# A change to a kernel

A Trainium2 kernel in raw Bass. Each change is traced through the code before it is run; then its result is given, and at the end why.

## The inputs

The reference program's inputs, by name, type and shape:

~~~text
x: float32 [4096, 128]
adj: float32 [4096, 4096]
L0_gnn_x2: float32 [4096, 128]
L0_gnn_eps1: float32 [1]
L0_gnn_eps2: float32 [1]
L0_gnn_W1: float32 [3, 128, 128]
L0_gnn_b1: float32 [3, 128]
L0_gnn_W2: float32 [3, 128, 128]
L0_gnn_b2: float32 [3, 128]
L0_gnn_Wm: float32 [128, 256]
L0_gnn_bm: float32 [128]
L1_gnn_W: float32 [128, 128]
L1_gnn_b: float32 [128]
~~~

## The kernel

This version passes the check below. Parts that the changes do not touch are left out, as marked.

~~~python
from contextlib import ExitStack
import concourse.bass as bass
from concourse import mybir
F32 = mybir.dt.float32
F32R = mybir.dt.float32r
ALU = mybir.AluOpType
ACT = mybir.ActivationFunctionType
AX = mybir.AxisListType
P = 128
LN_EPS = 1e-5
LAYERS = 3
CHUNKS = 8
LAG = 2
def groups1(c):
    return [2 * ((c // 2 + i // 2) % (CHUNKS // 2)) + i % 2 for i in range(CHUNKS)]
TILES1, UNITS1 = [], []
for c in range(CHUNKS):
    for i, q in enumerate(groups1(c)):
        TILES1.append((c, i, c, q))
        if i % 2 == 1:
            UNITS1.append((c, q // 2, len(TILES1) - 1))
        if i == 5 and c % 2 == 1 and c > LAG:
            TILES1.append((c, None, c - 1, c - LAG))
            UNITS1.append((c - 1, (c - LAG) // 2, len(TILES1) - 1))
TILES = len(TILES1)
END1 = [1 + max(n for n in range(TILES) if TILES1[n][0] == c) for c in range(CHUNKS)]
UNIT_OF1 = [min(U for U in range(len(UNITS1)) if n <= UNITS1[U][2]) for n in range(TILES)]
def groups2(c):
    return range(c // 2 * 2, CHUNKS)
ORDER = [0, 1, 2, 7, 4, 6, 5, 3]
TILES2 = ([(c, q) for c in (0, 1) for q in range(6)] + [(2, 2), (2, 3)] + [(c, q) for c in (0, 1) for q in (6, 7)]
          + [(2, q) for q in range(4, 8)] + [(c, q) for c in ORDER[3:] for q in groups2(c)])
M = len(TILES2)
FIRST = [min(m for m in range(M) if TILES2[m][0] == c) for c in ORDER]
LAST = [max(m for m in range(M) if TILES2[m][0] == c) for c in ORDER]
UNITS2 = []
UNIT_OF = []
for c, q in TILES2:
    if not UNITS2 or UNITS2[-1] != (c, q // 2):
        UNITS2.append((c, q // 2))
    UNIT_OF.append(len(UNITS2) - 1)
LAST_OF_UNIT = [max(m for m in range(M) if UNIT_OF[m] == n) for n in range(len(UNITS2))]
PLAIN = [1, 4, 7]
SPLIT = [q not in PLAIN for _, q in TILES2]
FIRST_OF_GROUP = {q: min(m for m in range(M) if TILES2[m][1] == q) for q in range(CHUNKS)}
TAKE_AT = [LAST[j] + 2 for j in range(CHUNKS)]
NORM_AT, TRANSPOSE_AT = [], []
for j in range(CHUNKS):
    TRANSPOSE_AT.append(max(TAKE_AT[j], NORM_AT[-1] - 3 if j else 0))
    NORM_AT.append(max(LAST[j] + 6, NORM_AT[-1] + 3 if j else 0))
NORM_END_AT = [m + 3 for m in NORM_AT]
STORE_AT = [m + 1 for m in NORM_END_AT]
POSTS_END = STORE_AT[-1] + 1
LOAD_Y_AT = [6, 8, 14, 17] + [STORE_AT[j] + 2 for j in range(CHUNKS - 4)]
STAY = CHUNKS - 2
BACK = [j for j in range(CHUNKS) if LAG <= ORDER[j] < STAY]
LOAD_PART_AT = [2, 8, 9] + [FIRST[BACK[i]] + 2 for i in range(len(BACK) - 3)]
BANK2 = [0, 1, 4, 3, 0, 2, 1, 4]
BEFORE = [max([i for i in range(j) if BANK2[i] == BANK2[j]], default=None) for j in range(CHUNKS)]
assert all(BANK2[ORDER.index(c)] == 2 + c % 2 for c in range(STAY, CHUNKS))
def program(nc, x, adj, x2, eps1, eps2, W1, b1, W2, b2, Wm, bm, W, b, out, y_dram, part_dram):
    N, D = x.shape
    G = 16
    CH = N // (32 * G)
    TB = 4
    UN = CH // 2
    UC = N // UN // 4
# ... lines 68 to 73 left out
    with ExitStack() as ctx:
        def sb(name, shape, dt=F32, c=ctx):
            return c.enter_context(nc.sbuf_tensor(name, shape, dt))
        def sem(name):
            return ctx.enter_context(nc.semaphore(name))
        Sh = sb("S_hi", [P, CH, TB, D], F32R)
        Sl = sb("S_lo", [P, CH, TB, D], F32R)
        S32 = sb("S_plain", [P, 2, TB, D])
        with ExitStack() as same:
            hid_hi = sb("hidden_hi", [P, 2, TB * P], F32R, same)
        hid = sb("hidden", [P, 2, TB * P])
        WT_hi = sb("mlp_T_hi", [P, 2 * LAYERS, P], F32R)
        WT = sb("weights_T", [P, 3, P])
        ident_r = sb("ident", [P, P], F32R)
# ... lines 88 to 105 left out
        R = sb("A_rows", [P, 2, G, UC])
        T = sb("A_cols", [P, T1, TB, G, 32])
        H = sb("A_hi", [P, 2, TB, G * 32], F32R)
        L = sb("A_lo", [P, 2, TB, G * 32], F32R)
        with ExitStack() as first:
            WT_lo = sb("mlp_T_lo", [P, 2 * LAYERS, P], F32R, first)
            hid_lo = sb("hidden_lo", [P, 2, TB * P], F32R, first)
            sb("pad", [P, 2 * P], F32, first)
# ... lines 114 to 120 left out
        yz_a = sb("y_z_a", [P, 2, TB, D])
        S32_late = sb("S_plain_late", [P, TB, D])
        part_in0 = sb("part_in0", [P, TB * P])
        L2 = sb("A_lo_2", [P, TB, G * 32], F32R)
        yz_b = sb("y_z_b", [P, 2, TB, D])
        part_in1 = sb("part_in1", [P, TB * P])
        part_in2 = sb("part_in2", [P, TB * P])
        R2 = sb("A_rows_2", [P, G, UC])
        T2 = sb("A_cols_2", [P, 2, TB, G, 32])
        ident = ident_r[:].bitcast(F32)
        yt = S32[:, 1].rearrange("p b d -> p (b d)")
        z_last = hid[:, 1].rearrange("p (b d) -> p b d", b=TB)
        yt_last = hid[:, 0]
        plain_S = dict(zip(PLAIN, (S32[:, 1], S32_late[:], S32[:, 0])))
        part_in = [part_in1, part_in0, part_in2]
        PI = len(part_in)
        yz = [yz_a[:, 0], yz_a[:, 1], yz_b[:, 0], yz_b[:, 1]]
        YZ = len(yz)
        r0, h0 = len(UNITS1) % 2, TILES % 2
        R_slot = [R[:, r0], R[:, 1 - r0], R2[:]]
        T_slot = [T[:, (TILES + i) % T1] for i in range(T1)] + [T2[:, 0], T2[:, 1], T_late[:]]
        H_slot = [H[:, h0], H[:, 1 - h0], H2[:]]
        L_slot = [L[:, h0], L[:, 1 - h0], L2[:]]
        SLOTS, RS, TS = len(H_slot), len(R_slot), len(T_slot)
        bank = [ctx.enter_context(nc.psum_tensor(f"bank{i}", [P, 512], F32)) for i in range(8)]
        acc, acc_S, hidp, V, U = bank[0:2], bank[2:4], bank[4:6], bank[6], bank[7]
        rows_in1 = [sem(f"rows_in1_{i}") for i in range(2)]
        first_in, first_t = sem("first_in"), sem("first_t")
        rows_in2 = [sem(f"rows_in2_{i}") for i in range(RS)]
        x_in = [[sem(f"x{t + 1}_in{v}") for v in range(UN)] for t in range(2)]
        weights_in = sem("weights_in")
# ... lines 152 to 155 left out
        wt_done, wt_ready, wt_low = sem("wt_done"), sem("wt_ready"), sem("wt_low")
        t_done, deg_half = sem("t_done"), sem("deg_half")
        h_done, l_done = sem("h_done"), sem("l_done")
        h_used, l_used, t_used = sem("h_used"), sem("l_used"), sem("t_used")
        acc1_done = sem("acc1_done")
        hid_val, hid_ready, hid_low, hid_done = sem("hid_val"), sem("hid_ready"), sem("hid_low"), sem("hid_done")
        deg_cols, deg_summed = sem("deg_cols"), sem("deg_summed")
        merged = sem("merged")
        norm_step, pow_done, y_done = sem("norm_step"), sem("pow_done"), sem("y_done")
        yt_done, yt_ready, support = sem("yt_done"), sem("yt_ready"), sem("support")
        s_step, sh_done, sl_done, yp_done = sem("s_step"), sem("sh_done"), sem("sl_done"), sem("yp_done")
        y_stored, plain_ready = sem("y_stored"), sem("plain_ready")
        part_taken, part_stored, part_used = sem("part_taken"), sem("part_stored"), sem("part_used")
        part_back = [sem(f"part_back{i}") for i in range(PI)]
        prod_ready, prod_t = sem("prod_ready"), sem("prod_t")
        y_back = [sem(f"y_back{i}") for i in range(YZ)]
        norm2_step, pow2_done, out_ready = sem("norm2_step"), sem("pow2_done"), sem("out_ready")
        stored = [sem(f"stored{i}") for i in range(YZ)]
        LOW_AT, LOW2_AT = (2, 3, 4), (1, 3, 4)
        HID = 2 * (LAYERS + 1)
        WT_PARTS = [(0, 4), (4, 6)]
        NORM, SSTEP, NORM2 = 11, 2, 5
        wT_bank = acc_S
        x_stage_buf = [hid[:].rearrange("p t (s d) -> p (t s) d", d=D),
                       S32[:].rearrange("p t s d -> p (t s) d")]
        t_late = T_late[:].rearrange("p t g i -> p (t g i)").rearrange("p (t s d) -> p t s d", t=2, d=D)
        stage = [x_stage_buf, [t_late[:, 0], t_late[:, 1]], x_stage_buf, x_stage_buf]
        w_stage = hid[:].rearrange("p t (s d) -> p (t s) d", d=D)
        w_last = S32[:, 0, 0, :]
        biases = S32[0:2 * LAYERS, 0, 1, :]
        def split_no(m):
            return sum(SPLIT[:m])
        def slot_free(eng, m, used):
            s = split_no(m)
            if s < 2:
                eng.wait_ge(used, TILES - 1 + s)
            elif s < SLOTS:
                eng.wait_ge(l_used, TILES)
            else:
                eng.wait_ge(used, TILES + s - SLOTS + 1)
        def tile_used(eng, m):
            if SPLIT[m]:
                eng.wait_ge(l_used, TILES + split_no(m) + 1)
            else:
                eng.wait_ge(t_used, m + 1 - split_no(m))
        def sums_before(n):
            return sum(i is not None for _, i, _, _ in TILES1[:n])
        def unit_free1(eng, unit):
            last = UNITS1[unit][2]
            if TILES1[last][1] is None:
                eng.wait_ge(t_done, last + 1)
            else:
                eng.wait_ge(deg_half, sums_before(last + 1))
        block = ctx.enter_context(nc.Block())
        @block.sync
        def _(sp):
            def load_rows(dst, c, v, signal):
                for a in range(4):
                    sp.dma_start(dst[32 * a:32 * a + 32], A_v[c // 2, c % 2, v, a]).then_inc(signal, 16)
            def load_rows1(n):
                load_rows(R[:, n % 2], UNITS1[n][0], UNITS1[n][1], rows_in1[n % 2])
            def load_x(v, ts=(0, 1)):
                for t in ts:
                    for a in range(4):
                        sp.dma_start(stage[v][t][32 * a:32 * a + 32], x_stage[t][v, a]).then_inc(x_in[t][v], 16)
            def load_weights():
                for t, w in enumerate((W1, W2)):
                    sp.dma_start(w_stage[:, 3 * t:3 * t + 3, :], w.rearrange("l e d -> e l d")).then_inc(weights_in, 16)
                sp.dma_start(w_stage[:, 6:8, :], Wm.rearrange("e (s d) -> e s d", s=2)).then_inc(weights_in, 16)
                sp.dma_start(w_last, W).then_inc(weights_in, 16)
                for t, bias in enumerate((b1, b2)):
                    sp.dma_start(biases[LAYERS * t:LAYERS * t + LAYERS], bias).then_inc(weights_in, 16)
            load_x(0, [0])
            for half in range(2):
                for a in range(4):
                    sp.dma_start(R[32 * a:32 * a + 32, 0, 8 * half:8 * half + 8],
                                 A_v[0, 0, 0, a][:, 8 * half:8 * half + 8]).then_inc(first_in if half == 0 else rows_in1[0], 16)
            load_x(0, [1])
            load_rows1(1)
# ... lines 235 to 250 left out
            for n, (c, v) in enumerate(UNITS2):
                if n < 2:
                    unit_free1(sp, len(UNITS1) - 2 + n)
                elif n < RS:
                    sp.wait_ge(l_used, TILES)
                else:
                    sp.wait_ge(t_done, TILES + LAST_OF_UNIT[n - RS] + 1)
                load_rows(R_slot[n % RS], c, v, rows_in2[n % RS])
        @block.gpsimd
        def _(pool):
# ... lines 261 to 266 left out
            for s in range(-3, 4):
                nc.gpsimd.affine_select(out=quad_sum[:], in_=quad_sum[:], compare_op=ALU.not_equal, fill=1.0,
                                        base=32 * s, pattern=[[-1, P]], channel_multiplier=1).then_inc(masks, 1)
                pool.wait_ge(masks, 8 + s)
            def low(dst, t, hi):
                return nc.gpsimd.tensor_tensor(dst.rearrange("p t n -> p (t n)"),
                                               t.rearrange("p t g i -> p (t g i)"),
                                               hi.rearrange("p t n -> p (t n)").bitcast(F32), ALU.subtract)
            def powers(pc):
                pool.wait_ge(norm_step, NORM * pc + NORM - 1)
                nc.gpsimd.tensor_tensor(rstd[:], var_eps[:], minus_half[:], ALU.pow).then_inc(pow_done, 1)
                nc.gpsimd.tensor_tensor(deg_pow[:], deg[:], minus_half[:], ALU.pow).then_inc(pow_done, 1)
            for n, (c, i, _, _) in enumerate(TILES1):
                pool.wait_ge(h_done, n + 1)
                if n >= 2:
                    pool.wait_ge(l_used, n - 1)
                low(L[:, n % 2], T[:, n % T1], H[:, n % 2]).then_inc(l_done, 1)
                if i == 5 and c > 0:
                    powers(c - 1)
            def powers2(j):
                pool.wait_ge(norm2_step, NORM2 * j + NORM2)
                nc.gpsimd.tensor_tensor(rstd[:], var_eps[:], minus_half[:], ALU.pow).then_inc(pow2_done, 1)
            for m in range(POSTS_END):
                if m < M and SPLIT[m]:
                    s = split_no(m)
                    pool.wait_ge(h_done, TILES + s + 1)
                    slot_free(pool, m, l_used)
                    low(L_slot[s % SLOTS], T_slot[m % TS], H_slot[s % SLOTS]).then_inc(l_done, 1)
                if m == 8:
                    powers(CH - 1)
                if m in NORM_AT:
                    powers2(NORM_AT.index(m))
        @block.scalar
        def _(act):
            nc_act = nc.scalar
            def load_consts():
                act.dma_start(bm_row[:], bm.rearrange("(o d) -> o d", o=1).to_broadcast([P, D])).then_inc(consts_in, 16)
                act.dma_start(b_row[:], b.rearrange("(o d) -> o d", o=1).to_broadcast([P, D])).then_inc(consts_in, 16)
                for t, e in enumerate((eps1, eps2)):
                    act.dma_start(ax_scale[:, t:t + 1], e.rearrange("(o d) -> o d", o=1).to_broadcast([P, 1])).then_inc(consts_in, 16)
            def x_high(v, t):
                act.wait_ge(x_in[t][v], 64)
                dst = Xh[t][:, 2 * v:2 * v + 2].rearrange("p h b d -> p b h d")
                nc_act.activation(dst, stage[v][t].rearrange("p (b h) d -> p b h d", h=2), ACT.Copy).then_inc(xh_done, 1)
            def high(dst, t):
                return nc_act.activation(dst.rearrange("p t n -> p (t n)"), t.rearrange("p t g i -> p (t g i)"), ACT.Copy)
            def take_ax(pc, t):
                if t == 0:
                    act.wait_ge(acc1_done, pc + 1)
                    if pc == 0:
                        act.wait_ge(scale_ready, 1)
                    else:
                        act.wait_ge(hid_ready, HID * pc)
                else:
                    act.wait_ge(l_used, END1[pc])
                nc_act.activation(hidp[t][:], acc[t][:], ACT.Copy, scale=ax_scale[:, t:t + 1]).then_inc(hid_val, 1)
            def hid_high(pc, layer):
                if layer == 0 and pc == 0:
                    act.wait_ge(wt_done, 1)
                elif layer == 0:
                    act.wait_ge(merged, pc)
                for t in range(2):
                    act.wait_ge(hid_val, 2 * LAYERS * pc + 2 * layer + t + 1)
                    nc_act.activation(hid_hi[:, t], hidp[t][:], ACT.Copy).then_inc(hid_ready, 1)
            def take_part(pc):
                act.wait_ge(l_used, END1[pc // 2 * 2 + 1])
                act.wait_ge(support, pc // 2 * 2 + 1)
                if pc > LAG:
                    act.wait_ge(part_stored, 16 * (pc - LAG))
                nc_act.activation(yt, acc_S[pc % 2][:], ACT.Copy).then_inc(part_taken, 1)
            def store_part(pc):
                act.wait_ge(part_taken, pc - LAG + 1)
                act.dma_start(part_dram[pc], yt).then_inc(part_stored, 16)
            def relu(pc, layer):
                for t in range(2):
                    act.wait_ge(hid_done, 2 * LAYERS * pc + 2 * layer + t + 1)
                    i = LAYERS * t + layer
                    if layer < LAYERS - 1:
                        nc_act.activation(hidp[t][:], hidp[t][:], ACT.Relu, bias=bT[:, i:i + 1]).then_inc(hid_val, 1)
                    else:
                        nc_act.activation(hid[:, t].rearrange("p (b a i) -> p a b i", a=4, b=TB),
                                          hidp[t][:].rearrange("p (a b i) -> p a b i", a=4, b=TB),
                                          ACT.Relu, bias=bT[:, i:i + 1]).then_inc(hid_ready, 1)
                if layer < LAYERS - 1:
                    hid_high(pc, layer + 1)
            def take_yt(pc, dst):
                act.wait_ge(yt_done, pc + 1)
                if pc > 0:
                    act.wait_ge(support, pc)
                if pc % 2 == 1 and LAG <= pc < STAY:
                    act.wait_ge(part_stored, 16 * (pc - LAG + 1))
                nc_act.activation(dst, U[:], ACT.Copy).then_inc(yt_ready, 1)
            def s_high(pc):
                act.wait_ge(s_step, SSTEP * pc + 2)
                nc_act.activation(Sh[:, pc], V[:].rearrange("p (b d) -> p b d", b=TB), ACT.Copy).then_inc(sh_done, 1)
            def store_y(pc, src):
                act.wait_ge(yp_done, pc + 1)
                for a in range(4):
                    act.dma_start(y_v[pc // 2, pc % 2, a], src[32 * a:32 * a + 32]).then_inc(y_stored, 16)
            for n, (c, i, _, _) in enumerate(TILES1):
# ... lines 367 to 370 left out
                if n == 0:
                    for half in range(2):
                        act.wait_ge(t_done if half else first_t, 1)
                        rows = slice(8 * half, 8 * half + 8)
                        last = nc_act.activation(H[:, 0].rearrange("p t (g i) -> p t g i", g=G)[:, :, rows],
                                                 T[:, 0, :, rows], ACT.Copy)
                    last.then_inc(h_done, 1)
                else:
                    act.wait_ge(t_done, n + 1)
                    if n >= 2:
                        act.wait_ge(h_used, n - 1)
                        act.wait_ge(l_done, n - 1)
                    high(H[:, n % 2], T[:, n % T1]).then_inc(h_done, 1)
                if c == 0:
                    if i % 2 == 0:
# ... lines 386 to 389 left out
                if i == 0:
                    take_ax(pc, 0)
                    take_ax(pc, 1)
                    hid_high(pc, 0)
                    if c == 1:
                        for k, (first, end) in enumerate(WT_PARTS):
                            nc_act.activation(WT_hi[:, first:end].rearrange("p s d -> p (s d)"),
                                              wT_bank[k][:, 0:P * (end - first)], ACT.Copy).then_inc(wt_ready, 1)
                        nc_act.activation(WT[:, 0:2].rearrange("p s d -> p (s d)"), wT_bank[1][:, 2 * P:], ACT.Copy).then_inc(wt_ready, 1)
                        nc_act.activation(WT[:, 2], V[:, 0:P], ACT.Copy).then_inc(wt_ready, 1)
                        nc_act.activation(bT[:], V[:, P:P + 2 * LAYERS], ACT.Copy).then_inc(wt_ready, 1)
                        act.wait_ge(wt_ready, 5)
                    if parts:
                        take_part(c - 2)
                if i == 1:
                    if pc > 0:
                        s_high(pc - 1)
                    if parts:
                        store_part(c - 2)
                if i in (2, 3, 4):
                    relu(pc, i - 2)
                if i == 3 and parts:
                    take_part(c - 1)
                if i == 4:
                    if parts:
                        store_part(c - 1)
                    if pc > 0:
                        store_y(pc - 1, S32[:, 0])
                if i == 7:
                    take_yt(pc, yt)
            def take_prod(j):
                tile_used(act, LAST[j])
                if j == 0:
                    act.wait_ge(support, CH)
                elif j == 1:
                    act.wait_ge(y_stored, 64 * CH)
                else:
                    act.wait_ge(prod_t, j - 1)
                nc_act.activation(hid[:, j % 2].rearrange("p (b a i) -> p a b i", a=4, b=TB),
                                  bank[BANK2[j]][:].rearrange("p (a b i) -> p a b i", a=4, b=TB), ACT.Copy).then_inc(prod_ready, 1)
            def load_y(j):
                k = ORDER[j]
                if j < YZ:
                    act.wait_ge(l_used, TILES)
                else:
                    act.wait_ge(stored[j % YZ], 64 * (j // YZ))
                act.wait_ge(y_stored, 64 * k + 64)
                for a in range(4):
                    act.dma_start(yz[j % YZ][32 * a:32 * a + 32], y_v[k // 2, k % 2, a]).then_inc(y_back[j % YZ], 16)
            def load_part(i):
                if i == 0:
                    act.wait_ge(l_used, TILES)
                elif i < PI:
                    act.wait_ge(norm_step, NORM * CH - 5)
                else:
                    act.wait_ge(part_used, i - PI + 1)
                act.wait_ge(part_stored, 16 * (ORDER[BACK[i]] - LAG + 1))
                act.dma_start(part_in[i % PI][:], part_dram[ORDER[BACK[i]]]).then_inc(part_back[i % PI], 16)
            def store_out(j):
                k = ORDER[j]
                act.wait_ge(out_ready, j + 1)
                for a in range(4):
                    act.dma_start(out_v[k // 2, k % 2, a], yz[j % YZ][32 * a:32 * a + 32]).then_inc(stored[j % YZ], 16)
            for m in range(POSTS_END):
                if m < M and SPLIT[m]:
                    act.wait_ge(t_done, TILES + m + 1)
                    slot_free(act, m, h_used)
                    slot_free(act, m, l_done)
                    high(H_slot[split_no(m) % SLOTS], T_slot[m % TS]).then_inc(h_done, 1)
                if m == 0:
                    take_ax(CH - 1, 0)
                    take_ax(CH - 1, 1)
                    hid_high(CH - 1, 0)
                if m == 2:
                    s_high(CH - 2)
                    relu(CH - 1, 0)
                if m == 3:
                    relu(CH - 1, 1)
                    store_y(CH - 2, S32[:, 0])
                if m == 5:
                    relu(CH - 1, 2)
                if m == 10:
                    take_yt(CH - 1, yt_last)
                if m == 13:
                    s_high(CH - 1)
                if m == 15:
                    store_y(CH - 1, z_last)
                for j in range(CHUNKS):
                    if m == TAKE_AT[j]:
# ... lines 479 to 489 left out
        def _(dve):
            def transpose_tile(dst, half, src):
                return nc.vector.transpose(dst, src.rearrange("p g (b h j) -> p h b g j", h=2, j=32)[:, half])
            def x_low(v, t):
                dve.wait_ge(xh_done, 2 * v + t + 1)
                hi = Xh[t][:, 2 * v:2 * v + 2].rearrange("p h b d -> p b h d").bitcast(F32)
                lo = Xl[t][:, 2 * v:2 * v + 2].rearrange("p h b d -> p b h d")
                nc.vector.tensor_tensor(lo, stage[v][t].rearrange("p (b h) d -> p b h d", h=2), hi,
                                        ALU.subtract).then_inc(xl_done, 1)
            def hid_low_part(pc, layer):
                for t in range(2):
                    dve.wait_ge(hid_ready, HID * pc + 2 * layer + t + 1)
                    nc.vector.tensor_tensor(hid_lo[:, t], hidp[t][:], hid_hi[:, t].bitcast(F32),
                                            ALU.subtract).then_inc(hid_low, 1)
            def steps(signal, base):
                count = [0]
                def step(ins):
                    count[0] += 1
                    ins.then_inc(signal, 1)
                    dve.wait_ge(signal, base + count[0])
                return step
            def moments_of(z, step):
                for i in range(TB):
                    last = nc.vector.bn_stats(stats[:, i], z[:, i])
                step(last)
                even, odd = stats[:, :, 0:3], stats[:, :, 3:6]
                nc.vector.tensor_tensor(mean[:], even[:, :, 1], odd[:, :, 1], ALU.add)
                nc.vector.tensor_tensor(mean_diff[:], even[:, :, 1], odd[:, :, 1], ALU.subtract)
                step(nc.vector.tensor_tensor(var_eps[:], even[:, :, 2], odd[:, :, 2], ALU.add))
                nc.vector.tensor_scalar(mean[:], mean[:], 0.5, None, ALU.mult)
                nc.vector.tensor_tensor(mean_diff[:], mean_diff[:], mean_diff[:], ALU.mult)
                step(nc.vector.tensor_scalar(var_eps[:], var_eps[:], 1.0 / D, LN_EPS, ALU.mult, ALU.add))
                step(nc.vector.scalar_tensor_tensor(var_eps[:], mean_diff[:], 0.25, var_eps[:], ALU.mult, ALU.add))
            def norm1(pc, z):
                step = steps(norm_step, NORM * pc)
                dve.wait_ge(deg_summed, pc + 1)
                for a in range(4):
                    last = nc.vector.tensor_scalar(deg[32 * a:32 * a + 32], U[32 * a:32 * a + 32, 4 * a:4 * a + 4],
                                                   1.0, None, ALU.add)
                step(last)
                step(nc.vector.tensor_scalar(deg_zero[:], deg[:], 0.0, None, ALU.is_equal))
                step(nc.vector.tensor_tensor(deg[:], deg[:], deg_zero[:], ALU.add))
                dve.wait_ge(merged, pc + 1)
                if pc > 0:
                    dve.wait_ge(y_stored, 64 * pc)
                step(nc.vector.tensor_tensor(z, V[:].rearrange("p (b d) -> p b d", b=TB),
                                             bm_row[:].unsqueeze(1).to_broadcast([P, TB, D]), ALU.add))
                step(nc.vector.tensor_tensor(z, z, Xh1[:, pc].bitcast(F32), ALU.add))
                step(nc.vector.tensor_tensor(z, z, Xl1[:, pc].bitcast(F32), ALU.add))
                moments_of(z, step)
            def norm1_end(pc, z):
                dve.wait_ge(pow_done, 2 * pc + 2)
                nc.vector.tensor_tensor(dinv[:], deg_pow[:], deg_zero[:], ALU.subtract).then_inc(norm_step, 1)
                for i in range(TB):
                    last = nc.vector.tensor_scalar(z[:, i], z[:, i], mean[:, i:i + 1], rstd[:, i:i + 1],
                                                   ALU.subtract, ALU.mult)
                last.then_inc(y_done, 1)
                dve.wait_ge(norm_step, NORM * pc + NORM)
                nc.vector.tensor_copy(dinv_all[:, pc], dinv[:])
            v4 = V[:].rearrange("p (b d) -> p b d", b=TB)
            def support_scale(pc):
                step = steps(s_step, SSTEP * pc)
                dve.wait_ge(support, pc + 1)
                step(nc.vector.tensor_tensor(v4, v4, b_row[:].unsqueeze(1).to_broadcast([P, TB, D]), ALU.add))
                for i in range(TB):
                    last = nc.vector.tensor_scalar(v4[:, i], v4[:, i], dinv[:, i:i + 1], None, ALU.mult)
                last.then_inc(s_step, 1)
            def support_end(pc, z):
                dve.wait_ge(sh_done, pc + 1)
                nc.vector.tensor_tensor(Sl[:, pc], v4, Sh[:, pc].bitcast(F32), ALU.subtract).then_inc(sl_done, 1)
                dve.wait_ge(y_done, pc + 1)
                for i in range(TB):
                    last = nc.vector.scalar_tensor_tensor(z[:, i], v4[:, i], dinv[:, i:i + 1], z[:, i], ALU.mult, ALU.add)
                last.then_inc(yp_done, 1)
            for n, (c, i, _, q) in enumerate(TILES1):
# ... lines 565 to 568 left out
                if n == 0:
                    dve.wait_ge(first_in, 64)
                    transpose_tile(T[:, 0, :, 0:G // 2], 0, rows[:, 0:G // 2]).then_inc(first_t, 1)
                    dve.wait_ge(rows_in1[0], 64)
                    transpose_tile(T[:, 0, :, G // 2:], 0, rows[:, G // 2:]).then_inc(t_done, 1)
                else:
                    dve.wait_ge(rows_in1[unit % 2], 64 * (unit // 2 + 1))
                    if n >= T1:
                        dve.wait_ge(l_done, n - T1 + 1)
                    transpose_tile(T[:, n % T1], q % 2, rows).then_inc(t_done, 1)
                if i is None:
                    continue
# ... lines 581 to 589 left out
                if n > 0:
                    for half in ([0, 1] if n == 1 else [i % 2]):
                        part = slice(8 * half, 8 * half + 8)
                        nc.vector.tensor_reduce(deg_part[:, i // 2, part], rows[:, part], AX.X, ALU.add).then_inc(deg_half, 1)
                if c == 0 and i > 0 and i % 2 == 0:
                    x_low(i // 2, 1)
                if c == 1 and i == 1:
                    dve.wait_ge(wt_ready, 5)
                    for k, (first, end) in enumerate(WT_PARTS):
                        nc.vector.tensor_tensor(WT_lo[:, first:end].rearrange("p s d -> p (s d)"),
                                                wT_bank[k][:, 0:P * (end - first)],
                                                WT_hi[:, first:end].rearrange("p s d -> p (s d)").bitcast(F32),
                                                ALU.subtract).then_inc(wt_low, 1)
                if c > 0 and i in LOW_AT:
                    hid_low_part(c - 1, LOW_AT.index(i))
                if c >= 2 and i == 1:
                    support_scale(c - 2)
                if c >= 2 and i == 2:
                    support_end(c - 2, S32[:, 0])
                if c > 0 and i == 5:
                    norm1(c - 1, S32[:, 0])
                if c > 0 and i == 6:
                    norm1_end(c - 1, S32[:, 0])
                if i == 7:
                    if c > 0:
                        dve.wait_ge(deg_summed, c)
                    dve.wait_ge(deg_half, CH * c + CH)
                    nc.vector.tensor_reduce(deg_quad[:], deg_part[:].rearrange("p u g -> p g u"), AX.X,
                                            ALU.add).then_inc(deg_cols, 1)
            def plain(i):
                q = PLAIN[i]
                nc.vector.tensor_tensor(plain_S[q], Sh[:, q].bitcast(F32), Sl[:, q].bitcast(F32),
                                        ALU.add).then_inc(plain_ready, 1)
            def norm2(j):
                z, k = yz[j % YZ], ORDER[j]
                u4 = U[:].rearrange("p (b d) -> p b d", b=TB)
                step = steps(norm2_step, NORM2 * j)
                dve.wait_ge(prod_t, j + 1)
                dve.wait_ge(y_back[j % YZ], 64 * (j // YZ + 1))
                for i in range(TB):
                    last = nc.vector.scalar_tensor_tensor(z[:, i], u4[:, i], dinv_all[:, k, i:i + 1], z[:, i],
                                                          ALU.mult, ALU.add)
                step(last)
                moments_of(z, step)
            def norm2_end(j):
                z = yz[j % YZ]
                dve.wait_ge(pow2_done, j + 1)
                for i in range(TB):
                    last = nc.vector.tensor_scalar(z[:, i], z[:, i], mean[:, i:i + 1], rstd[:, i:i + 1],
                                                   ALU.subtract, ALU.mult)
                last.then_inc(out_ready, 1)
            for m in range(POSTS_END):
                if m < M:
                    n = UNIT_OF[m]
                    dve.wait_ge(rows_in2[n % RS], 64 * (n // RS + 1))
                    if m < T1:
                        dve.wait_ge(l_done, TILES - T1 + 1 + m)
                    elif m < TS - 1:
                        dve.wait_ge(l_used, TILES)
                    elif m < TS:
                        dve.wait_ge(hid_done, 2 * LAYERS * CH)
                    elif SPLIT[m - TS]:
                        dve.wait_ge(l_done, TILES + split_no(m - TS) + 1)
                    else:
                        tile_used(dve, m - TS)
                    transpose_tile(T_slot[m % TS], TILES2[m][1] % 2, R_slot[n % RS]).then_inc(t_done, 1)
                if m in LOW2_AT:
                    hid_low_part(CH - 1, LOW2_AT.index(m))
                if m == 2:
                    support_scale(CH - 2)
                    plain(0)
                if m == 3:
                    support_end(CH - 2, S32[:, 0])
                    dve.wait_ge(l_used, TILES)
                    plain(1)
                if m == 8:
                    norm1(CH - 1, z_last)
                if m == 10:
                    norm1_end(CH - 1, z_last)
                if m == 13:
                    support_scale(CH - 1)
                if m == 14:
                    support_end(CH - 1, z_last)
                    dve.wait_ge(sl_done, CH)
                    dve.wait_ge(y_stored, 64 * (CH - 1))
                    plain(2)
                if m in NORM_END_AT:
                    norm2_end(NORM_END_AT.index(m))
                if m in NORM_AT:
                    norm2(NORM_AT.index(m))
        @block.tensor
        def _(pe):
            mm = nc.tensor.matmul
            def transpose_weights():
                pe.wait_ge(weights_in, 96)
                pe.wait_ge(masks, 11)
                for i in range(8):
                    nc.tensor.transpose(wT_bank[i // 4][:, P * (i % 4):P * (i % 4) + P], w_stage[:, i], ident)
                nc.tensor.transpose(V[:, 0:P], w_last, ident)
                nc.tensor.transpose(V[:, P:P + 2 * LAYERS], biases, ident_r[0:2 * LAYERS, 0:2 * LAYERS].bitcast(F32)).then_inc(wt_done, 1)
            def layer(pc, i):
                if i == 0 and pc == 0:
                    pe.wait_ge(wt_low, 2)
                for t in range(2):
                    pe.wait_ge(hid_ready, HID * pc + 2 * i + t + 1)
                    pe.wait_ge(hid_low, 2 * LAYERS * pc + 2 * i + t + 1)
                    w = LAYERS * t + i
                    mm(hidp[t][:], WT_hi[:, w], hid_hi[:, t], start=True, stop=False)
                    mm(hidp[t][:], WT_lo[:, w], hid_hi[:, t], start=False, stop=False)
                    mm(hidp[t][:], WT_hi[:, w], hid_lo[:, t], start=False, stop=True).then_inc(hid_done, 1)
            def degrees(pc):
                pe.wait_ge(deg_cols, pc + 1)
                if pc > 0:
                    pe.wait_ge(yt_ready, pc)
                mm(U[:, 0:G], quad_sum[:], deg_quad[:], start=True, stop=True).then_inc(deg_summed, 1)
            def merge(pc):
                pe.wait_ge(hid_ready, HID * (pc + 1))
                if pc > 0:
                    pe.wait_ge(yp_done, pc)
                for i in range(TB):
                    for t in range(2):
                        last = mm(V[:, P * i:P * i + P], hid[:, t, P * i:P * i + P], WT[:, t],
                                  start=t == 0, stop=t == 1)
                last.then_inc(merged, 1)
            def transpose_y(pc, z):
                pe.wait_ge(y_done, pc + 1)
                for i in range(TB):
                    last = nc.tensor.transpose(U[:, P * i:P * i + P], z[:, i], ident)
                last.then_inc(yt_done, 1)
            def supports(pc, yt):
                pe.wait_ge(yt_ready, pc + 1)
                for i in range(TB):
                    last = mm(V[:, P * i:P * i + P], yt[:, P * i:P * i + P], WT[:, 2], start=True, stop=True)
                last.then_inc(support, 1)
            for n, (c, i, rc, q) in enumerate(TILES1):
                there = i is None or q <= c - LAG
                x_too = i is not None
                pe.wait_ge(h_done, n + 1)
                for t in range(2 if x_too else 0):
                    if c == 0 and i % 2 == 0:
                        pe.wait_ge(xl_done, i + t + 1)
                    if i == 0 and c > 0:
                        pe.wait_ge(hid_val, 2 * LAYERS * (c - 1) + t + 1)
                    for kk in range(TB):
                        mm(acc[t][:], Xh[t][:, q, kk], H[:, n % 2, kk], start=i == 0 and kk == 0, stop=False)
                        last = mm(acc[t][:], Xl[t][:, q, kk], H[:, n % 2, kk], start=False, stop=False)
                if there:
                    pe.wait_ge(sh_done, q + 1)
                    pe.wait_ge(sl_done, q + 1)
                    if q == 0 and rc >= LAG + 2:
                        pe.wait_ge(part_taken, rc - LAG - 1)
                    for kk in range(TB):
                        mm(acc_S[rc % 2][:], Sh[:, q, kk], H[:, n % 2, kk], start=q == 0 and kk == 0, stop=False)
                        last = mm(acc_S[rc % 2][:], Sl[:, q, kk], H[:, n % 2, kk], start=False, stop=False)
                last.then_inc(h_used, 1)
                if c == 0:
                    if i == 7:
                        transpose_weights()
                elif x_too:
                    if i == 2:
                        degrees(c - 1)
                    if i == 6:
                        transpose_y(c - 1, S32[:, 0])
                    if i == 7:
                        supports(c - 1, yt)
                pe.wait_ge(l_done, n + 1)
                for t in range(2 if x_too else 0):
                    for kk in range(TB):
                        last = mm(acc[t][:], Xh[t][:, q, kk], L[:, n % 2, kk], start=False, stop=i == 7 and kk == TB - 1)
                    if i == 7 and t == 0:
                        last.then_inc(acc1_done, 1)
                if there:
                    end = rc < STAY and q == groups2(rc)[0] - 1
                    for kk in range(TB):
                        last = mm(acc_S[rc % 2][:], Sh[:, q, kk], L[:, n % 2, kk], start=False,
                                  stop=end and kk == TB - 1)
                last.then_inc(l_used, 1)
                if x_too and c > 0:
                    if i < LAYERS:
                        layer(c - 1, i)
                    if i == 3:
                        merge(c - 1)
            def transpose_product(j):
                pe.wait_ge(prod_ready, j + 1)
                if j == 0:
                    pe.wait_ge(yt_ready, CH)
                else:
                    pe.wait_ge(norm2_step, NORM2 * (j - 1) + 1)
                for i in range(TB):
                    last = nc.tensor.transpose(U[:, P * i:P * i + P], hid[:, j % 2, P * i:P * i + P], ident)
                last.then_inc(prod_t, 1)
            def begin(j):
                if j < 2:
                    pe.wait_ge(hid_val, 2 * LAYERS * (CH - 1) + j + 1)
                    return
                if ORDER[j] >= STAY:
                    return
                i = BACK.index(j)
                if BEFORE[j] is None:
                    pe.wait_ge(hid_ready, HID * CH)
                else:
                    pe.wait_ge(prod_ready, BEFORE[j] + 1)
                pe.wait_ge(part_back[i % PI], 16 * (i // PI + 1))
                mm(bank[BANK2[j]][:], ident, part_in[i % PI][:], start=True, stop=False).then_inc(part_used, 1)
            for m in range(POSTS_END):
                if m < M:
                    k, q = TILES2[m]
                    j = ORDER.index(k)
                    if m in (0, FIRST_OF_GROUP[CH - 2]):
                        pe.wait_ge(sh_done, CH - 2 if m == 0 else CH - 1)
                        pe.wait_ge(sl_done, CH - 2 if m == 0 else CH - 1)
                    if m == FIRST[j]:
                        begin(j)
                    a = bank[BANK2[j]][:]
                    fresh = m == FIRST[j] and j < 2
                    if SPLIT[m]:
                        slot = split_no(m) % SLOTS
                        pe.wait_ge(h_done, TILES + split_no(m) + 1)
                        for kk in range(TB):
                            mm(a, Sh[:, q, kk], H_slot[slot][:, kk], start=fresh and kk == 0, stop=False)
                            last = mm(a, Sl[:, q, kk], H_slot[slot][:, kk], start=False, stop=False)
                        last.then_inc(h_used, 1)
                    else:
                        pe.wait_ge(t_done, TILES + m + 1)
                        if m == FIRST_OF_GROUP[q]:
                            pe.wait_ge(plain_ready, PLAIN.index(q) + 1)
                        for kk in range(TB):
                            last = mm(a, plain_S[q][:, kk], T_slot[m % TS][:, kk].rearrange("p g i -> p (g i)"),
                                      start=False, stop=m == LAST[j] and kk == TB - 1)
                        last.then_inc(t_used, 1)
                if m == 2:
                    degrees(CH - 1)
                if m == 4:
                    merge(CH - 1)
                if m == 8:
                    transpose_y(CH - 1, z_last)
                if m == 10:
                    supports(CH - 1, yt_last)
                if m in TRANSPOSE_AT:
                    transpose_product(TRANSPOSE_AT.index(m))
                if m < M and SPLIT[m]:
                    pe.wait_ge(l_done, TILES + split_no(m) + 1)
                    for kk in range(TB):
                        last = mm(a, Sh[:, q, kk], L_slot[slot][:, kk], start=False, stop=False)
                    last.then_inc(l_used, 1)
                if m in (0, 1, 2):
                    layer(CH - 1, m)
_INS = ["x", "adj", "L0_gnn_x2", "L0_gnn_eps1", "L0_gnn_eps2", "L0_gnn_W1", "L0_gnn_b1", "L0_gnn_W2", "L0_gnn_b2",
        "L0_gnn_Wm", "L0_gnn_bm", "L1_gnn_W", "L1_gnn_b"]
def kernel(**inputs):
    import numpy as np
    import concourse.bacc as bacc
    from concourse.bass_utils import run_bass_kernel_spmd as run
    nc = bacc.Bacc("TRN2", target_bir_lowering=False, num_devices=1)
    arrays, args = {}, []
    for name in _INS:
        a = np.ascontiguousarray(inputs[name])
        arrays["in_" + name] = a
        args.append(nc.dram_tensor("in_" + name, a.shape, mybir.dt.from_np(a.dtype), kind="ExternalInput").ap())
    shape = inputs["x"].shape
    args.append(nc.dram_tensor("out_0", shape, F32, kind="ExternalOutput").ap())
    args.append(nc.dram_tensor("y_scratch", shape, F32, kind="Internal").ap())
    args.append(nc.dram_tensor("part_scratch", (STAY, P, 512), F32, kind="Internal").ap())
    program(nc, *args)
    return run(nc, [arrays], core_ids=[0]).results[0]["out_0"]
~~~

## The check

Each version is built for the chip and then run in the instruction-level simulator with its race detector on. The run must end, and the outputs must be finite and agree with the reference within bounds. A version can fail by a data race, a semaphore race, a deadlock, NaN or inf, wrong values, a read of memory that it has not written, or a refusal by the build. The simulator fills memory that was never written with NaN and refuses most reads of bytes that still belong to an earlier tile.

## Change 1, to the kernel above

~~~diff
--- before.py
+++ after.py
@@ -131,7 +131,7 @@
         yt = S32[:, 1].rearrange("p b d -> p (b d)")
         z_last = hid[:, 1].rearrange("p (b d) -> p b d", b=TB)
         yt_last = hid[:, 0]
-        plain_S = dict(zip(PLAIN, (S32[:, 1], S32_late[:], S32[:, 0])))
+        plain_S = dict(zip(PLAIN, (S32_late[:], S32[:, 1], S32[:, 0])))
         part_in = [part_in1, part_in0, part_in2]
         PI = len(part_in)
         yz = [yz_a[:, 0], yz_a[:, 1], yz_b[:, 0], yz_b[:, 1]]
@@ -171,7 +171,7 @@
         y_back = [sem(f"y_back{i}") for i in range(YZ)]
         norm2_step, pow2_done, out_ready = sem("norm2_step"), sem("pow2_done"), sem("out_ready")
         stored = [sem(f"stored{i}") for i in range(YZ)]
-        LOW_AT, LOW2_AT = (2, 3, 4), (1, 3, 4)
+        LOW_AT, LOW2_AT = (2, 4, 5), (2, 4, 6)
         HID = 2 * (LAYERS + 1)
         WT_PARTS = [(0, 4), (4, 6)]
         NORM, SSTEP, NORM2 = 11, 2, 5
@@ -281,7 +281,7 @@
                 if n >= 2:
                     pool.wait_ge(l_used, n - 1)
                 low(L[:, n % 2], T[:, n % T1], H[:, n % 2]).then_inc(l_done, 1)
-                if i == 5 and c > 0:
+                if i == 6 and c > 0:
                     powers(c - 1)
             def powers2(j):
                 pool.wait_ge(norm2_step, NORM2 * j + NORM2)
@@ -399,24 +399,24 @@
                         nc_act.activation(WT[:, 2], V[:, 0:P], ACT.Copy).then_inc(wt_ready, 1)
                         nc_act.activation(bT[:], V[:, P:P + 2 * LAYERS], ACT.Copy).then_inc(wt_ready, 1)
                         act.wait_ge(wt_ready, 5)
-                    if parts:
-                        take_part(c - 2)
-                if i == 1:
+                    if pc > 0:
+                        take_yt(pc - 1, yt)
+                if i == 1 and parts:
+                    take_part(c - 2)
+                if i == 2:
                     if pc > 0:
                         s_high(pc - 1)
                     if parts:
                         store_part(c - 2)
-                if i in (2, 3, 4):
-                    relu(pc, i - 2)
-                if i == 3 and parts:
-                    take_part(c - 1)
+                if i in (3, 4, 5):
+                    relu(pc, i - 3)
                 if i == 4:
                     if parts:
-                        store_part(c - 1)
+                        take_part(c - 1)
                     if pc > 0:
                         store_y(pc - 1, S32[:, 0])
-                if i == 7:
-                    take_yt(pc, yt)
+                if i == 5 and parts:
+                    store_part(c - 1)
             def take_prod(j):
                 tile_used(act, LAST[j])
                 if j == 0:
@@ -460,13 +460,14 @@
                     take_ax(CH - 1, 0)
                     take_ax(CH - 1, 1)
                     hid_high(CH - 1, 0)
-                if m == 2:
+                    take_yt(CH - 2, yt)
+                if m == 3:
                     s_high(CH - 2)
                     relu(CH - 1, 0)
-                if m == 3:
+                if m == 5:
                     relu(CH - 1, 1)
                     store_y(CH - 2, S32[:, 0])
-                if m == 5:
+                if m == 6:
                     relu(CH - 1, 2)
                 if m == 10:
                     take_yt(CH - 1, yt_last)
@@ -602,13 +603,13 @@
                                                 ALU.subtract).then_inc(wt_low, 1)
                 if c > 0 and i in LOW_AT:
                     hid_low_part(c - 1, LOW_AT.index(i))
-                if c >= 2 and i == 1:
+                if c >= 2 and i == 2:
                     support_scale(c - 2)
-                if c >= 2 and i == 2:
+                if c >= 2 and i == 3:
                     support_end(c - 2, S32[:, 0])
-                if c > 0 and i == 5:
+                if c > 0 and i == 6:
                     norm1(c - 1, S32[:, 0])
-                if c > 0 and i == 6:
+                if c > 0 and i == 7:
                     norm1_end(c - 1, S32[:, 0])
                 if i == 7:
                     if c > 0:
@@ -656,12 +657,13 @@
                 if m in LOW2_AT:
                     hid_low_part(CH - 1, LOW2_AT.index(m))
                 if m == 2:
-                    support_scale(CH - 2)
+                    dve.wait_ge(l_used, TILES)
                     plain(0)
                 if m == 3:
+                    support_scale(CH - 2)
+                    plain(1)
+                if m == 4:
                     support_end(CH - 2, S32[:, 0])
-                    dve.wait_ge(l_used, TILES)
-                    plain(1)
                 if m == 8:
                     norm1(CH - 1, z_last)
                 if m == 10:
@@ -748,10 +750,12 @@
                 elif x_too:
                     if i == 2:
                         degrees(c - 1)
-                    if i == 6:
+                    if i in (1, 2, 3):
+                        layer(c - 1, i - 1)
+                    if i == 7:
                         transpose_y(c - 1, S32[:, 0])
-                    if i == 7:
-                        supports(c - 1, yt)
+                    if i == 0 and c > 1:
+                        supports(c - 2, yt)
                 pe.wait_ge(l_done, n + 1)
                 for t in range(2 if x_too else 0):
                     for kk in range(TB):
@@ -764,11 +768,8 @@
                         last = mm(acc_S[rc % 2][:], Sh[:, q, kk], L[:, n % 2, kk], start=False,
                                   stop=end and kk == TB - 1)
                 last.then_inc(l_used, 1)
-                if x_too and c > 0:
-                    if i < LAYERS:
-                        layer(c - 1, i)
-                    if i == 3:
-                        merge(c - 1)
+                if i == 4 and c > 0:
+                    merge(c - 1)
             def transpose_product(j):
                 pe.wait_ge(prod_ready, j + 1)
                 if j == 0:
@@ -817,9 +818,13 @@
                             last = mm(a, plain_S[q][:, kk], T_slot[m % TS][:, kk].rearrange("p g i -> p (g i)"),
                                       start=False, stop=m == LAST[j] and kk == TB - 1)
                         last.then_inc(t_used, 1)
-                if m == 2:
+                if m == 0:
+                    supports(CH - 2, yt)
+                if m in (1, 2, 4):
+                    layer(CH - 1, (1, 2, 4).index(m))
+                if m == 4:
                     degrees(CH - 1)
-                if m == 4:
+                if m == 6:
                     merge(CH - 1)
                 if m == 8:
                     transpose_y(CH - 1, z_last)
@@ -832,8 +837,6 @@
                     for kk in range(TB):
                         last = mm(a, Sh[:, q, kk], L_slot[slot][:, kk], start=False, stop=False)
                     last.then_inc(l_used, 1)
-                if m in (0, 1, 2):
-                    layer(CH - 1, m)
 _INS = ["x", "adj", "L0_gnn_x2", "L0_gnn_eps1", "L0_gnn_eps2", "L0_gnn_W1", "L0_gnn_b1", "L0_gnn_W2", "L0_gnn_b2",
         "L0_gnn_Wm", "L0_gnn_bm", "L1_gnn_W", "L1_gnn_b"]
 def kernel(**inputs):
~~~

### Trace

1. The diff, in order.
- `plain_S`: group 1 moves to `S32_late`, group 4 to `S32[:, 1]` (the bytes of `yt`).
- `LOW_AT` becomes (2,4,5) and `LOW2_AT` becomes (2,4,6); these place `hid_low_part` (`hid_lo`, sem `hid_low`).
- Pool: `powers` moves to i == 6.
- ACT phase 1: `take_yt(pc-1)` at i=0, `take_part(c-2)` at 1, `s_high` and `store_part` at 2, `relu` at 3,4,5, second `take_part` and `store_y` at 4, second `store_part` at 5.
- ACT phase 2: `take_yt(6)` at m=0, `s_high` and relu 0 at 3, relu 1 at 5, relu 2 at 6.
- DVE phase 1: support_scale/end at i=2/3, norm1/norm1_end at 6/7. Phase 2: a wait on `l_used` and `plain(0)` at m=2, scale and `plain(1)` at 3, support_end at 4.
- PE phase 1: layers at i=1,2,3 between `h_used` and `l_done`, transpose_y at 7, `supports(c-2)` at 0, merge after i=4. Phase 2: supports(6) at m=0, layers at m=1,2,4, degrees at 4, merge at 6.

2. `supports(c-2)` at i=0 waits for `yt_ready` c-1, which comes from ACT's `take_yt(c-2)` at i=0. Before it, ACT waits for `acc1_done` c, `l_used` END1[c-1] and `merged` c-1, all met in chunk c-1. U was filled by `transpose_y` at i=7 of chunk c-1. V's reader norm1(c-2) precedes through `y_done`, `yt_done` and `yt_ready`. For c=5, `take_yt(3)` waits for `part_stored` 32; parts 2 and 3 were stored in chunk 4. This closes.

3. Can PE hang in `layer(c-1, 1)` at i=2? With n the index of that tile, PE has given `h_used` n+1 and `l_used` n. `hid_low` for layer 1 comes from DVE at i=4, tile n+2, whose transpose needs `l_done` n+3-T1. Pool reaches `l_done` n+2, since low of tile n+1 needs only `l_used` n. ACT's high of n+1 needs `h_used` n, and its relu 0 at i=3 has its `hid_done`. DVE at i=3 waits for `sh_done`, given by ACT at i=2. So it proceeds for every T1 ≥ 1. Layer 2 at i=3 against DVE at i=5 has the same distances.

4. Merge after i=4 waits for relu 2 (ACT i=5, whose high needs only i=3's `h_used`) and `yp_done` c-1 (DVE i=3). norm1 at i=6 waits for `merged` c and `y_stored` 64(c-1), which `store_y(c-2)` at i=4 supplies. Pool's `powers` at i=6 follows, then norm1_end and `y_done` at DVE i=7, which frees PE at i=7. No cycle appears in phase 1.

5. Part takes: c=4 has q=0 at i=4 and wants `part_taken` 1; ACT takes part 2 at i=1 after `support` 3. c=6 has q=0 at i=2 and wants `part_taken` 3; part 4 is taken at i=1. The extra tile of c=7 needs q=5, whose `sl_done` 6 comes at DVE i=3. These are satisfied.

6. New plain buffers: `plain(0)` writes `S32_late` behind `dve.wait_ge(l_used, TILES)`. `plain(1)` writes `yt` just after `support_scale(6)` has waited for `support` 7, so its reader `supports(6)` is finished. PE's waits for `plain_ready` 1 at m=1 and 2 at m=4 match groups 1 and 4.

7. Phase 2, first trips. PE m=0: `supports(6)` gets `yt_ready` 7 from ACT m=0. PE m=1: `plain_ready` 1 and layer 0's `hid_low` 44 both come from DVE m=2. PE m=2: layer 1 needs ACT's relu 0 at m=3 and `hid_low` 46 from DVE m=4. DVE m=3 serves ACT m=3 through `s_step` 14. PE m=4: layer 2 needs `hid_low` 6·7+4+2 = 48, which DVE increments at m=6.

8. What must DVE pass before that? The transpose at the top of each m has `elif m < TS: dve.wait_ge(hid_done, 2 * LAYERS * CH)`, that is 48, for the slot `T_late` at m = TS-1. `TS` is T1+3 (T1 slots, two of `T2`, `T_late`), so the wait stands at m = T1+2. `hid_done` 48 is the last matmul of layer(7, 2). If T1+2 ≤ 6, DVE waits for PE's layer 2 while that layer waits for DVE's m=6. At m=6 itself the transpose also precedes `hid_low_part`.

9. T1's line is left out, so it is bounded from printed lines. With the old `LOW2_AT` ending at 4, T1=2 puts the wait at m=4, ahead of the last `hid_low`, and the passing version would hang; so T1 ≥ 3. From above, space: CHUNKS 8 gives N=4096, UC=256. Sh+Sl 32768, S32 4096, hid 4096, WT_hi 3072, WT 1536, ident 512, R 32768, H+L 32768, WT_lo+hid_lo+pad 8192 bytes. Xh and Xl for two inputs take 4·16384 = 65536. The sum is 185344, before small tensors and T at 8192 per slot.

10. T1=3 gives 209920 and T1=4 gives 218112. The Trainium skill puts usable SBUF at about 208 KiB per partition, 212992 bytes, after the descriptor scratch. So T1=3 fits with about 3,000 bytes for small tensors, and T1=4 and above do not. T1=4 would hang as well (wait at m=6, above the subtraction). Only T1 ≥ 5, 226304 bytes before small tensors, would escape.

11. With T1=3: DVE at m=5 waits for `hid_done` 48. PE at m=4, its plain matmuls and `t_used` done, is in layer 2 waiting for `hid_low` 47 and 48. ACT reaches relu 2 at m=6 at the latest and waits there. Nobody else increments `hid_low`. In the earlier version the last `hid_low` came at m=4, one trip before this wait.

12. Other places: merge at m=6, transpose_y at m=8 and supports at m=10 lie beyond the stop. No unordered access was found before it, and the new operands are of kinds already used on those engines. The cycle should occur on every schedule; the only reservation is the unprinted T1. The forecast is a deadlock between DVE at m=5 and PE at m=4.

Verdict before the run: it deadlocks (chance of passing: 5 in 100).

### Result

The version deadlocked.

~~~text
DeadlockException: Deadlock detected!
simulate(): machine quiescent with 6 timeline(s) still parked — deadlock:
  Core 0: DVE waits for PE, PE waits for ACT, ACT waits for DVE.
  Core 0: DVE is stuck at I-2393 (StreamTranspose, kernel.py:493): hid_done (Sem135) is 46 and must be >= 48. PE I-5271 (Matmult, kernel.py:701) would add 1, but comes 3 instructions after I-5268, where PE is stuck; 1 more instruction would add to it.
  Core 0: PE is stuck at I-5268 (EventSemaphore, just before kernel.py:699): hid_ready (Sem133) is 60 and must be >= 61. ACT I-1353 (Activation, kernel.py:330) would add 1, but comes 4 instructions after I-1346, where ACT is stuck; 3 more instructions would add to it.
  Core 0: ACT is stuck at I-1346 (EventSemaphore, just before kernel.py:312): t_done (Sem124) is 72 and must be >= 73. DVE I-2393 (StreamTranspose, kernel.py:493) would add 1, but DVE is stuck at it; 34 more instructions would add to it.
  Core 0: PL is stuck at I-637 (EventSemaphore, just before kernel.py:272): h_done (Sem126) is 70 and must be >= 71. ACT I-1347 (Activation, kernel.py:312) would add 1, but comes 1 instruction after I-1346, where ACT is stuck; 20 more instructions would add to it.
  Core 0: SP is stuck at I-296 (DMACopy, kernel.py:214): t_done (Sem124) is 72 and must be >= 73. DVE I-2393 (StreamTranspose, kernel.py:493) would add 1, but DVE is stuck at it; 34 more instructions would add to it.
~~~

## Trying a fix

Steps 8 and 11 found it: DVE at m=5 has `hid_done` 46, needs 48. ACT joins the cycle: `relu(CH - 1, 1)` would give `hid_ready` 61, behind m=5's `t_done` 73. Repair: relu 1 and `hid_low_part` 2 at m=4, layer 1 earlier, relu 0 before `s_high`.

~~~diff
--- before.py
+++ after.py
@@ -172,5 +172,5 @@
         norm2_step, pow2_done, out_ready = sem("norm2_step"), sem("pow2_done"), sem("out_ready")
         stored = [sem(f"stored{i}") for i in range(YZ)]
-        LOW_AT, LOW2_AT = (2, 4, 5), (2, 4, 6)
+        LOW_AT, LOW2_AT = (2, 4, 5), (2, 3, 4)
         HID = 2 * (LAYERS + 1)
         WT_PARTS = [(0, 4), (4, 6)]
@@ -463,8 +463,9 @@
                     take_yt(CH - 2, yt)
                 if m == 3:
+                    relu(CH - 1, 0)
                     s_high(CH - 2)
-                    relu(CH - 1, 0)
+                if m == 4:
+                    relu(CH - 1, 1)
                 if m == 5:
-                    relu(CH - 1, 1)
                     store_y(CH - 2, S32[:, 0])
                 if m == 6:
~~~

All three low parts now precede DVE's m=5 wait. At m=3 relu 0 feeds the low part of layer 1, then `support_scale` feeds `s_high`; PE's layer 1 at m=2 feeds relu 1 at m=4, and PE's layer 2 at m=4 gives `hid_done` 48. No buffer, wait or count changes. The new order at m=3 closes on paper. The remaining risk is a race or later wait that the deadlock hid, or one resting on lines left out. Chance of passing: 88 in 100.

The patched version passed the check.

The run confirms that the new order at m=3 to m=5 lets the program end with no race reported and outputs within bounds; the patched version was not run on a chip. It cures the fault. It gives up part of the change: relu 1 and the subtractions of layers 1 and 2 run on earlier trips, and `s_high` follows relu 0. `support_scale` placed above the subtraction at m=3 could spare that swap (not tried).

## Why change 1 failed

The rule comes from code and message: each engine's waits stand in its queue, so nothing that a wait needs may stand behind it. Before the change relu 1 ran at m=3 and the last subtraction at m=4, both before tile 5. The Trainium skill's hang page, "Debugging Trainium Hangs", lists unsatisfiable semaphore waits as a usual cause, so a chip would hang too (not run).

The trace in hindsight. The trace's forecast was right. Steps 8 to 10 decided it: the final-count wait at m = T1+2. Step 11 is false in two places. PE "waiting for `hid_low` 47 and 48" is wrong: it stops one wait earlier, on `hid_ready`. "ACT reaches relu 2 at m=6 at the latest and waits there" is wrong: ACT stops at m=5, before relu 1. The trace thus missed the link through ACT, though its `hid_low` cycle is real; the patched version had to move both. T1 is unprinted; steps 9 and 10 inferred 3, also leaning on left-out Xh and Xl shapes. The message settles it: the stuck tile is 73 - 67 - 1 = 5, so T1+2 = 5.

To carry over. When work on a chain is moved to later trips of several in-order queues, compare each wait on a count of that chain (here the final count, at the first use of a reused slot) with the trip at which every producer that the count needs, on every engine, now runs.
